# A change to a kernel

A Trainium2 kernel in raw Bass. Each change is traced through the code before it is run; then its result is given, and at the end why.

## The inputs

From the reference program:

~~~python
kernel_name = 'mk_seq_preln_d4_jaxref_r8_f6d837'
~~~

The reference program's inputs, by name, type and shape:

~~~text
L0_attn_resid_pre: float32 [1, 2048, 128]
L0_attn_W_Q: float32 [16, 128, 64]
L0_attn_b_Q: float32 [16, 64]
L0_attn_W_K: float32 [16, 128, 64]
L0_attn_b_K: float32 [16, 64]
L0_attn_W_V: float32 [16, 128, 64]
L0_attn_b_V: float32 [16, 64]
L0_attn_W_O: float32 [16, 64, 128]
L0_attn_b_O: float32 [128]
L0_attn_ln1_w: float32 [128]
L0_attn_ln1_b: float32 [128]
L0_attn_ln2_w: float32 [128]
L0_attn_ln2_b: float32 [128]
L0_ffn_w_q: float32 [128, 2048]
L0_ffn_bn_gamma: float32 [2048]
L0_ffn_bn_beta: float32 [2048]
L0_ffn_keys: float32 [8, 32, 2, 128]
L0_ffn_down_embed: float32 [1024, 128]
L0_ffn_up_embed: float32 [1024, 128]
L1_attn_w_qkv: float32 [128, 192]
L1_attn_w_o: float32 [128, 128]
L1_ffn_Wr: float32 [128, 9]
L1_ffn_Wg: float32 [9, 128, 352]
L1_ffn_Wu: float32 [9, 128, 352]
L1_ffn_Wd: float32 [9, 352, 128]
L2_attn_Wk: float32 [128, 1024]
L2_attn_Wv: float32 [128, 1024]
L2_attn_Wo: float32 [1024, 128]
L2_attn_gate: float32 [16, 2]
L2_attn_freqs: float32 [16, 64]
L2_ffn_wqkv: float32 [2, 128, 1536]
L2_ffn_q_scale: float32 [2, 64]
L2_ffn_k_scale: float32 [2, 64]
L2_ffn_wo: float32 [2, 512, 128]
L2_ffn_ln_g: float32 [2, 128]
L2_ffn_ln_b: float32 [2, 128]
L2_ffn_w1: float32 [2, 128, 682]
L2_ffn_b1: float32 [2, 682]
L2_ffn_w2: float32 [2, 341, 128]
L2_ffn_b2: float32 [2, 128]
L3_attn_W_in: float32 [128, 648]
L3_attn_conv_w: float32 [384, 16]
L3_attn_conv_b: float32 [384]
L3_attn_dt_bias: float32 [8]
L3_attn_A_log: float32 [8]
L3_attn_D: float32 [8]
L3_attn_init_states: float32 [8, 32, 64]
L3_attn_norm_w: float32 [256]
L3_attn_W_out: float32 [256, 128]
L3_attn_W_nl: float32 [128, 128]
L3_attn_b_nl: float32 [128]
L3_ffn_W_router: float32 [128, 8]
L3_ffn_b_router: float32 [8]
L3_ffn_W1: float32 [8, 128, 512]
L3_ffn_b1: float32 [8, 512]
L3_ffn_W2: float32 [8, 512, 128]
L3_ffn_b2: float32 [8, 128]
~~~

## The kernel

This version passes the check below. Parts that the changes do not touch are left out, as marked.

~~~python
import itertools
from contextlib import ExitStack, contextmanager
import concourse.bass as bass
import concourse.mybir as mybir
import numpy as np
F32 = mybir.dt.float32
BF16 = mybir.dt.bfloat16
I32 = mybir.dt.int32
U32 = mybir.dt.uint32
ALU = mybir.AluOpType
ACT = mybir.ActivationFunctionType
AX_X = mybir.AxisListType.X
P = 128
T = 2048
NT = T // P
D = 128
BANK = 512
NB = T // BANK
TPB = BANK // P
LN_EPS = 1e-5
COUNT = itertools.count()
def bcast(ap, shape):
    return ap.broadcast_to(shape)
@contextmanager
def sublayer(nc):
    sems = []
    with ExitStack() as ctx:
        class Space:
            def sb(self, name, shape, dt=F32):
                return ctx.enter_context(nc.sbuf_tensor(f"{name}_{next(COUNT)}", shape, dt))
            def ps(self, name, shape, dt=F32):
                return ctx.enter_context(nc.psum_tensor(f"{name}_{next(COUNT)}", shape, dt))
            def sem(self, name):
                s = nc.alloc_semaphore(f"{name}_{next(COUNT)}")
                sems.append(s)
                return s
# ... lines 37 to 47 left out
        def _(sync):
            sync.wait_ge(sem, 16 * count)
@scoped
def layernorm(nc, sp, K, src, dst, dstT=None, scale=None, bias=None):
# ... lines 52 to 88 left out
        def _(pe):
            for b in range(NB if dstT is not None else 0):
                pe.wait_ge(normed, (b + 1) * TPB)
                for j in range(TPB):
                    last = nc.tensor.transpose(turned[:, b, j * P:(j + 1) * P], dst[:, b * TPB + j, :], K.ident[:, :])
                last.then_inc(turned_ready, 1)
@scoped
def transpose_tokens(nc, sp, K, src, dst, scale=None, bias=None):
# ... lines 97 to 117 left out
def l0_attention(nc, X, K, W):
    H, DH = 16, 64
    DA = DH + 1
    PAIRS = H // 2
    items = [(b, h, k) for b in range(NB - 1, -1, -1) for h in range(2) for k in range(TPB * (b + 1))]
    NI = len(items)
    last_of = {(b, h): n for n, (b, h, k) in enumerate(items)}
    outputs = list(last_of)
    on_diagonal = [k >= TPB * b for b, h, k in items]
    masks_to = [sum(on_diagonal[:n + 1]) for n in range(NI)]
    def width(b, k):
        return min(BANK, (b + 1) * BANK - k * P)
    proj = [(kind, b) for b in range(NB) for kind in ("q", "V", "k", "suffix")]
    spread = {"q": {"hi": (0,), "mid": (1,)}, "k": {"hi": (0, 1), "mid": (0, 1)}}
# ... lines 132 to 148 left out
    with sublayer(nc) as sp:
# ... lines 150 to 157 left out
        wo = sp.sb("wo", [P, PAIRS, D])
# ... lines 159 to 201 left out
        prob = sp.sb("prob", [P, 3, BANK])
        zsum = sp.sb("z_sum", [P, 2, TPB, DA])
        rden = sp.sb("rden", [P, 2, TPB])
        z = sp.sb("z", [P, NT, 2 * DH])
        zT = sp.sb("zT", [P, BANK])
        psS = sp.ps("scores", [P, 3, BANK])
        psO = sp.ps("outs", [P, 2, BANK])
# ... lines 209 to 212 left out
        S = {n: sp.sem(n) for n in names}
# ... lines 214 to 230 left out
            def _(pool):
                nc.gpsimd.memset(later[:, NT - 1, :], 0.0)
                for h in range(2):
                    nc.gpsimd.tensor_copy(sufN[:, :, h, DH:DA], behind[:, :].unsqueeze(2))
        with nc.Block() as block:
            @block.gpsimd
            def _(pool):
                for i, t in enumerate(range(NT - 2, -1, -1)):
                    if i >= 1:
                        pool.wait_ge(S["later_step"], i)
                    nc.gpsimd.tensor_tensor(later[:, t, :], later[:, t + 1, :], x[:, t + 1, :], ALU.add).then_inc(S["later_step"], 1)
# ... lines 242 to 259 left out
            def _(dve):
                for n in range(2 * NB):
                    b = n if n < NB else 2 * NB - 1 - n
                    dve.wait_ge(S["ring_ready"], n + 1)
                    nc.vector.tensor_copy((xT if n < NB else xsufT)[:, b * BANK:(b + 1) * BANK], psR[:, n % 3, :]).then_inc(S["dve_used"], 1)
        def heads_pass(pair, nxt, do_b, do_a):
# ... lines 266 to 277 left out
            def spread_block(copy, u, part, src, done):
                kind, b = u
# ... lines 280 to 283 left out
            with nc.Block() as block:
                @block.tensor
                def _(pe):
                    def qk(n):
# ... lines 288 to 293 left out
                    def pv(n):
# ... lines 295 to 308 left out
                    def unit(u):
                        n, kind, b, ps = number[u], u[0], u[-1], bank(u)
# ... lines 311 to 354 left out
                def _(act):
# ... lines 356 to 365 left out
                    def copy_out(u):
                        kind, b, ps = u[0], u[-1], bank(u)
# ... lines 368 to 406 left out
                def _(pool):
# ... lines 408 to 411 left out
                    for s in range(len(steps)):
                        if do_b and s < NI and on_diagonal[s]:
                            pool.wait_ge(S["exp_done"], s + 1)
                            v = prob[:, s % 3, 0:P]
                            nc.gpsimd.affine_select(out=v, in_=v, compare_op=ALU.is_ge, fill=0.0, base=0, pattern=[[1, P]],
                                                    channel_multiplier=-1).then_inc(S["mask_done"], 1)
                @block.sync
                def _(sync):
                    if do_a:
                        for h in range(2):
                            wait_read(sync, ("row", h))
                            sync.dma_start(qN[DH:DA, h, :], nmaxT[:, h, :]).then_inc(S["row_moved"], 16)
                @block.vector
                def _(dve):
                    def read(u):
                        kind, b, ps = u[0], u[-1], bank(u)
# ... lines 428 to 517 left out
def l0_experts(nc, X, K, W):
    H, KD, NK, TOP = 8, 128, 32, 8
    C = 2 * H
    EC = NK * NK // P
    with sublayer(nc) as sp:
        xn = sp.sb("xn", [P, NT, D])
# ... lines 524 to 529 left out
        G = sp.sb("gelu_hidden", [P, EC, T])
# ... lines 531 to 548 left out
    ps = sp.ps("hidden", [P, 8, BANK])
# ... lines 550 to 553 left out
        def _(pe):
            for n in range(EC * NB):
                if n >= 8:
                    pe.wait_ge(gelu_done, n - 7)
                nc.tensor.matmul(ps[:, n % 8, :], downT[:, (n // NB) * P:(n // NB + 1) * P], xT[:, (n % NB) * BANK:(n % NB + 1) * BANK],
                                 start=True, stop=True).then_inc(hidden_ready, 1)
        @block.scalar
        def _(act):
            for n in range(EC * NB):
                act.wait_ge(hidden_ready, n + 1)
                nc.scalar.activation(G[:, n // NB, (n % NB) * BANK:(n % NB + 1) * BANK], ps[:, n % 8, :], ACT.Gelu_apprx_tanh).then_inc(gelu_done, 1)
@scoped
def l0_queries(nc, sp, K, wq_all, xT, keysT, bn, sim, C, NK):
    U = P // NK
# ... lines 568 to 578 left out
    S = {n: sp.sem(n) for n in ("wq_ready keys_ready q_ready stats_ready mv_ready std_ready rstd_ready a_ready ma_ready b_ready q_normed "
                                "sim_ready sim_copied turned").split()}
    with nc.Block() as block:
        @block.gpsimd
        def _(pool):
            nc.gpsimd.memset(kw[:, :, :], 0.0)
# ... lines 585 to 587 left out
            def _(pool):
                for i in range(U):
                    nc.gpsimd.tensor_copy(wq[:, i * P:(i + 1) * P], wq_all[:, bass.ds(c4 * (U * P) + i * P, P)]).then_inc(S["wq_ready"], 1)
                for i in range(U):
                    nc.gpsimd.tensor_copy(kw[:, i, i * NK:(i + 1) * NK], keysT[:, bass.ds(c4 * U + i, 1), :].rearrange("p a n -> p (a n)")).then_inc(S["keys_ready"], 1)
# ... lines 593 to 650 left out
def l0_select(nc, sp, X, K, sim, G, up, H, NK, TOP, EC):
    U = 8
    RING = 3
    simt = sp.sb("sim_tile", [P, 2, 2 * H, NK])
    top = sp.sb("top_keys", [P, 2 * H, TOP])
    pairs = sp.sb("pair_sums", [P, H, TOP, TOP])
# ... lines 657 to 662 left out
    sums = sp.sb("all_sums", [P, RING, NK * NK])
# ... lines 664 to 668 left out
    psY = sp.ps("out", [P, BANK])
    names = ("tile_ready top_ready pairs_ready best_ready shifted_ready exp8_ready z_ready rz_ready diag_ready "
             "sums_ready exps_ready picked_ready added weighted_ready out_ready y_added").split()
    S = {n: sp.sem(n) for n in names}
    with nc.Fori(0, NT // U) as t4:
        with nc.Block() as block:
# ... lines 675 to 686 left out
            def _(act):
# ... lines 688 to 694 left out
                for n in range(U * H):
# ... lines 696 to 702 left out
                    if n >= RING:
                        act.wait_ge(S["added"], n - RING + 1)
                    nc.scalar.activation(diag[:, n % RING, :], K.ident[:, :], ACT.Identity, scale=rz[:, u % 2, h:h + 1]).then_inc(S["diag_ready"], 1)
# ... lines 706 to 710 left out
            def _(dve):
# ... lines 712 to 715 left out
                def pair_sums(u):
                    dve.wait_ge(S["top_ready"], 2 * H * (u + 1))
                    nc.vector.tensor_tensor(pairs[:, :, :, :], bcast(top[:, 0:H, :].unsqueeze(3), [P, H, TOP, TOP]),
                                            bcast(top[:, H:2 * H, :].unsqueeze(2), [P, H, TOP, TOP]), ALU.add).then_inc(S["pairs_ready"], 1)
# ... lines 720 to 728 left out
                def one_over_sums(u):
# ... lines 730 to 732 left out
                    nc.vector.reciprocal(rz[:, u % 2, :], z[:, :]).then_inc(S["rz_ready"], 1)
                def weigh(u):
                    dve.wait_ge(S["added"], (u + 1) * H)
                    nc.vector.tensor_tensor(weighted[:, :, :], psW[:, u % 2, :, :].rearrange("p b (c n) -> p (b c) n", n=P),
                                            G[:, :, bass.ds((t4 * U + u) * P, P)], ALU.mult).then_inc(S["weighted_ready"], 1)
                def add_out(u):
                    dve.wait_ge(S["out_ready"], u + 1)
                    xt = X[:, bass.ds(t4 * U + u, 1), :].rearrange("p a n -> p (a n)")
                    nc.vector.tensor_tensor(xt, xt, psY[:, 0:D], ALU.add).then_inc(S["y_added"], 1)
# ... lines 742 to 746 left out
                for n in range(U * H):
                    u, h = n // H, n % H
                    dve.wait_ge(S["exps_ready"], n + 1)
                    if n >= RING:
                        dve.wait_ge(S["added"], n - RING + 1)
                    nc.vector.scalar_tensor_tensor(out=picked[:, n % RING, :], in0=sums[:, n % RING, :], scalar=best[:, u % 2, h, TOP - 1:TOP],
                                                   in1=exps[:, n % RING, :], op0=ALU.is_ge, op1=ALU.mult).then_inc(S["picked_ready"], 1)
# ... lines 754 to 769 left out
            def _(pe):
                def out(u):
                    pe.wait_ge(S["weighted_ready"], u + 1)
                    if u >= 1:
                        pe.wait_ge(S["y_added"], u)
                    for e in range(EC):
                        last = nc.tensor.matmul(psY[:, 0:D], weighted[:, e, :], up[:, e, :], start=(e == 0), stop=(e == EC - 1))
                    last.then_inc(S["out_ready"], 1)
                for n in range(U * H):
# ... lines 779 to 781 left out
                    for e in range(EC):
                        last = nc.tensor.matmul(psW[:, u % 2, e // TPB, (e % TPB) * P:(e % TPB + 1) * P], picked[:, n % RING, e * P:(e + 1) * P],
                                                diag[:, n % RING, :], start=(h == 0 and e % TPB == 0), stop=(h == H - 1), skip_group_check=True)
                    last.then_inc(S["added"], 1)
                    if h == 1 and u >= 1:
                        out(u - 1)
                out(U - 1)
        nc.gpsimd.sem_clear(sem_range(S))
        nc.all_engine_barrier()
def l1_attention(nc, X, K, W):
    H, G, HD = 16, 4, 8
# ... lines 793 to 804 stand in the diff
    ZT = sp.sb("ZT", [P, T])
    psY = sp.ps("y", [P, 2, BANK])
    w_loaded = sp.sem("w_loaded")
    y_ready = sp.sem("y_ready")
    y_added = sp.sem("y_added")
    transpose_tokens(nc, K, Z, ZT)
    with nc.Block() as block:
        @block.sync
        def _(sync):
            sync.dma_start(w[:, :], w_dram).then_inc(w_loaded, 16)
        @block.tensor
        def _(pe):
            pe.wait_ge(w_loaded, 16)
            for b in range(NB):
                if b >= 2:
                    pe.wait_ge(y_added, b - 1)
                for j in range(TPB):
                    t = b * TPB + j
                    last = nc.tensor.matmul(psY[:, b % 2, j * D:(j + 1) * D], ZT[:, t * P:(t + 1) * P], w[:, :], start=True, stop=True)
                last.then_inc(y_ready, 1)
        @block.vector
        def _(dve):
            for b in range(NB):
                dve.wait_ge(y_ready, b + 1)
                xb = X[:, b * TPB:(b + 1) * TPB, :].rearrange("p t d -> p (t d)")
                nc.vector.tensor_tensor(xb, xb, psY[:, b % 2, :], ALU.add).then_inc(y_added, 1)
@scoped
def l1_qkv(nc, sp, X, K, W, QS, KS, V, xn, H, G, HD):
    N = H + G
    HALF = HD // 2
    xT = sp.sb("xT", [P, T])
    layernorm(nc, K, X, xn, xT)
    w = sp.sb("w_qkv", [P, (N + G) * HD])
    trig = sp.sb("rope", [P, 2, NT, HALF])
    qk = sp.sb("qk", [P, NT, N, HD])
    sq = sp.sb("squares", [P, NT, N, HD])
    nrm = sp.sb("norms", [P, 2, NT * N])
    rot = sp.sb("rotated", [P, NT, N, HD])
    parts = sp.sb("parts", [P, 3, NT * N, HD], BF16)
    stack = sp.sb("stack", [P, NT * N, 9, HD], BF16)
    tmp = stack[:, 0:2 * NT * N // 9 + 1, :, :].rearrange("p a i d -> p (a i d)")[:, 0:2 * NT * N * HD].bitcast(F32).rearrange(
        "p (t n d) -> p t n d", t=NT, n=N)
    identb = sp.sb("identb", [P, P], BF16)
    psP = sp.ps("qkv", [P, 4, BANK])
    psT = sp.ps("turned", [72, 4, 2 * BANK], BF16)
    names = ("loaded qkv_ready qkv_copied sq_ready ss_ready nrm_ready eps_added rn_ready normed "
             "c_ready s_ready rotated part1 rest1 part2 rest2 part3 stacked identb_ready turned_ready dve_copied act_copied").split()
    S = {n: sp.sem(n) for n in names}
    with nc.Block() as block:
        @block.sync
        def _(sync):
            sync.dma_start(w[:, :], W["L1_attn_w_qkv"]).then_inc(S["loaded"], 16)
            sync.dma_start(trig[:, :, :, :], W["rope8"]).then_inc(S["loaded"], 16)
        @block.tensor
        def _(pe):
            pe.wait_ge(S["loaded"], 32)
            WD = (N + G) * HD
# ... lines 862 to 870 left out
            st = stack[:, :, :, :].rearrange("p (t n) i d -> p t n (i d)", n=N)
            for n in range(2 * N):
# ... lines 873 to 877 left out
        def stack_out(n):
            h, half = n // 2, n % 2
            return (QS[:, h, half * 1024:(half + 1) * 1024] if h < H else KS[:, h - H, half * 1024:(half + 1) * 1024])
        def stack_views(i, t):
            part = parts[:, i, :, :].rearrange("p (t n) d -> p t n d", n=N)[:, t, :, :]
            to = stack[:, :, :, :].rearrange("p (t n) i d -> p t n i d", n=N)[:, t, :, :, :]
            return ((to[:, 0:H, 3 * i:3 * i + 3, :], bcast(part[:, 0:H, :].unsqueeze(2), [P, H, 3, HD])),
                    (to[:, H:N, i:9:3, :], bcast(part[:, H:N, :].unsqueeze(2), [P, G, 3, HD])))
        @block.scalar
        def _(act):
            for n in range(NT // 2):
                act.wait_ge(S["qkv_ready"], n + 1)
                src = psP[:, n % 4, 0:2 * (N + G) * HD].rearrange("p (t c) -> p t c", t=2)
                nc.scalar.copy(qk[:, 2 * n:2 * n + 2, :, :].rearrange("p t n d -> p t (n d)"), src[:, :, 0:N * HD]).then_inc(S["qkv_copied"], 1)
                nc.scalar.copy(V[:, 2 * n:2 * n + 2, :, :], src[:, :, N * HD:].rearrange("p t (g d) -> p t g d", d=HD)).then_inc(S["qkv_copied"], 1)
# ... lines 893 to 900 left out
            for n in range(1, 2 * N, 2):
# ... lines 902 to 904 left out
        def _(pool):
            nc.gpsimd.tensor_copy(identb[:, :], K.ident[:, :]).then_inc(S["identb_ready"], 1)
        @block.vector
        def _(dve):
            dve.wait_ge(S["qkv_copied"], NT)
            flat = "p t n d -> p (t n d)"
            nc.vector.tensor_tensor(sq[:, :, :, :].rearrange(flat), qk[:, :, :, :].rearrange(flat), qk[:, :, :, :].rearrange(flat), ALU.mult).then_inc(S["sq_ready"], 1)
# ... lines 912 to 916 left out
            nc.vector.reciprocal(nrm[:, 1, :], nrm[:, 0, :]).then_inc(S["rn_ready"], 1)
            dve.wait_ge(S["rn_ready"], 1)
            nc.vector.tensor_tensor(sq[:, :, :, :].rearrange("p t n d -> p (t n) d"), qk[:, :, :, :].rearrange("p t n d -> p (t n) d"),
                                    bcast(nrm[:, 1, :].unsqueeze(2), [P, NT * N, HD]), ALU.mult).then_inc(S["normed"], 1)
            dve.wait_ge(S["normed"], 1)
            dve.wait_ge(S["loaded"], 32)
            sh = [P, NT, N, HALF]
            cos, sin = (bcast(trig[:, i, :, :].unsqueeze(2), sh) for i in range(2))
            x1, x2 = sq[:, :, :, 0:HALF], sq[:, :, :, HALF:HD]
            nc.vector.tensor_tensor(rot[:, :, :, 0:HALF], x1, cos, ALU.mult).then_inc(S["c_ready"], 1)
            nc.vector.tensor_tensor(rot[:, :, :, HALF:HD], x2, cos, ALU.mult).then_inc(S["c_ready"], 1)
            nc.vector.tensor_tensor(tmp[:, :, :, 0:HALF], x2, sin, ALU.mult).then_inc(S["s_ready"], 1)
            nc.vector.tensor_tensor(tmp[:, :, :, HALF:HD], x1, sin, ALU.mult).then_inc(S["s_ready"], 1)
            dve.wait_ge(S["c_ready"], 2)
            dve.wait_ge(S["s_ready"], 2)
            nc.vector.tensor_tensor(qk[:, :, :, 0:HALF], rot[:, :, :, 0:HALF], tmp[:, :, :, 0:HALF], ALU.subtract).then_inc(S["rotated"], 1)
            nc.vector.tensor_tensor(qk[:, :, :, HALF:HD], rot[:, :, :, HALF:HD], tmp[:, :, :, HALF:HD], ALU.add).then_inc(S["rotated"], 1)
            dve.wait_ge(S["rotated"], 2)
            v, rest = qk[:, :, :, :].rearrange(flat), rot[:, :, :, :].rearrange(flat)
# ... lines 936 to 941 left out
            dve.wait_ge(S["part2"], 1)
            nc.vector.tensor_tensor(v, rest, part[1], ALU.subtract).then_inc(S["rest2"], 1)
            dve.wait_ge(S["rest2"], 1)
            nc.vector.tensor_copy(part[2], v).then_inc(S["part3"], 1)
            dve.wait_ge(S["part3"], 1)
            for t in range(NT):
                for out, src in stack_views(2, t):
                    last = nc.vector.tensor_copy(out, src)
            last.then_inc(S["stacked"], 1)
            for n in range(0, 2 * N, 2):
# ... lines 952 to 1077 stand in the diff
    br = sp.sb("b_router", [P, E])
    logit = sp.sb("logits", [P, NT, E])
    best = sp.sb("best", [P, NT, 8])
    ex = sp.sb("exp_logits", [P, NT, E])
    zz = sp.sb("z", [P, 2, NT])
    ps = sp.ps("logits", [P, NT, 16])
    S = {n: sp.sem(n) for n in "loaded logits_ready copied best_ready shifted exp_done masked sum_ready rz_ready".split()}
    with nc.Block() as block:
        @block.sync
        def _(sync):
            sync.dma_start(wr[:, :], wr_dram).then_inc(S["loaded"], 16)
            if br_dram is not None:
                sync.dma_start(br[:, :], br_dram.partition_broadcast(P)).then_inc(S["loaded"], 16)
        @block.tensor
        def _(pe):
            pe.wait_ge(S["loaded"], 16 if br_dram is None else 32)
            for t in range(NT):
                last = nc.tensor.matmul(ps[:, t, 0:E], xT[:, t * P:(t + 1) * P], wr[:, :], start=True, stop=True)
            last.then_inc(S["logits_ready"], 1)
        @block.vector
        def _(dve):
# ... lines 1099 to 1101 left out
            else:
                dve.wait_ge(S["loaded"], 32)
                nc.vector.tensor_tensor(logit[:, :, :], ps[:, :, 0:E], bcast(br[:, :].unsqueeze(1), [P, NT, E]), ALU.add).then_inc(S["copied"], 1)
# ... lines 1105 to 1111 left out
            dve.wait_ge(S["exp_done"], 1)
# ... lines 1113 to 1116 left out
            nc.vector.reciprocal(zz[:, 1, :], zz[:, 0, :]).then_inc(S["rz_ready"], 1)
            dve.wait_ge(S["rz_ready"], 1)
            nc.vector.tensor_tensor(cw[:, :, :], cw[:, :, :], bcast(zz[:, 1, :].unsqueeze(2), [P, NT, E]), ALU.mult)
        @block.scalar
        def _(act):
            act.wait_ge(S["shifted"], 1)
            nc.scalar.activation(ex[:, :, :], ex[:, :, :], ACT.Exp).then_inc(S["exp_done"], 1)
def load_experts(nc, sp, E, F, up_drams, down_dram, b1_dram=None):
# ... lines 1125 to 1141 left out
def expert_mlps(nc, sp, X, K, xT, cw, E, U, F, weights):
# ... lines 1143 to 1153 left out
    psY = sp.ps("y", [P, 2, BANK])
    S = {n: sp.sem(n) for n in "w_ready gu_ready silu_done sig_done hid_done y_ready y_added".split()}
# ... lines 1156 to 1163 left out
            def _(pool):
                for u in range(U):
                    nc.gpsimd.tensor_copy(w1[:, u, :, :], w1_all[:, :, bass.ds((eu * U + u) * F, F)]).then_inc(S["w_ready"], 1)
# ... lines 1167 to 1230 left out
def l1_experts(nc, X, K, W):
    E, F = 9, 352
    with sublayer(nc) as sp:
        xn = sp.sb("xn", [P, NT, D])
# ... lines 1235 to 1240 left out
def l3_experts(nc, X, K, W):
    E, F = 8, 512
    with sublayer(nc) as sp:
        xn = sp.sb("xn", [P, NT, D])
# ... lines 1245 to 1252 left out
            def _(dve):
                nc.vector.memset(xn[:, :, E:], 0.0)
                nc.vector.tensor_copy(xn[:, :, 0:E], cw[:, :, :])
        project_add(nc, K, xn, W["L3_ffn_b2"], X)
def l2_attention(nc, X, K, W):
    with sublayer(nc) as sp:
        xn = sp.sb("xn", [P, NT, D])
# ... lines 1260 to 1263 left out
def l2_memories(nc, sp, X, K, W, xT, Y):
    C = 8
# ... lines 1266 to 1276 left out
    wo = sp.sb("wo", [P, C, D])
    U = 4
    N = U * NB
# ... lines 1280 to 1289 left out
    psY = sp.ps("y", [P, 4, BANK])
# ... lines 1291 to 1294 left out
    S = {n: sp.sem(n) for n in names}
# ... lines 1296 to 1298 left out
        def _(sync):
            sync.dma_start(gate[:, :, :], W["L2_attn_gate"]).then_inc(loaded, 16)
            sync.dma_start(freq[:, :], W["L2_attn_freqs"]).then_inc(loaded, 16)
            sync.dma_start(rs[:, :], W["rsqrt_t"]).then_inc(loaded, 16)
            sync.dma_start(wo[:, :, :], W["L2_attn_Wo"].rearrange("(c f) n -> f c n", f=P)).then_inc(loaded, 16)
            sync.wait_ge(loaded, 64)
# ... lines 1305 to 1313 left out
        def _(dve):
            nc.vector.memset(consts[:, 0:1], ROUND)
            nc.vector.memset(consts[:, 1:2], float(np.pi / 2))
            nc.vector.memset(cs[1][0][:, 0:1], 0.0)
            nc.vector.memset(cs[1][1][:, 0:1], 0.0)
            nc.vector.memset(Y[:, :, :], 0.0)
# ... lines 1320 to 1324 left out
            def _(sync):
                sync.dma_start(wk[:, :], W["L2_attn_Wk"][:, bass.ds(cu * (U * P), U * P)]).then_inc(S["w_loaded"], 16)
                sync.dma_start(wv[:, :], W["L2_attn_Wv"][:, bass.ds(cu * (U * P), U * P)]).then_inc(S["w_loaded"], 16)
# ... lines 1328 to 1401 left out
                def add(b):
                    dve.wait_ge(S["y_ready"], N - NB + b + 1)
                    yb = Y[:, b * TPB:(b + 1) * TPB, :].rearrange("p t n -> p (t n)")
                    nc.vector.tensor_tensor(yb, yb, psY[:, b, :], ALU.add)
# ... lines 1406 to 1440 left out
        def _(dve):
            for t in range(NT):
                nc.vector.scalar_tensor_tensor(out=X[:, t, :], in0=Y[:, t, :], scalar=rs[:, t:t + 1], in1=X[:, t, :], op0=ALU.mult, op1=ALU.add)
# ... lines 1444 to 1450 left out
        def _(sync):
            sync.dma_start(dst[1:P, :, HF:D], src[0:P - 1, :, HF:D]).then_inc(shifted, 16)
            sync.dma_start(dst[0:1, 1:NT, HF:D], src[P - 1:P, 0:NT - 1, HF:D]).then_inc(shifted, 16)
            sync.wait_ge(shifted, 32)
        @block.vector
        def _(dve):
            nc.vector.memset(dst[0:1, 0, HF:D], 0.0)
        @block.scalar
        def _(act):
            nc.scalar.copy(dst[:, :, 0:HF], src[:, :, 0:HF])
# ... lines 1461 to 1467 left out
        def _(pe):
            for b in range(NB):
                for j in range(TPB):
                    last = nc.tensor.transpose(turned[:, b, j * P:(j + 1) * P], src[:, b * TPB + j, :], K.ident[:, :])
                last.then_inc(turned_ready, 1)
        @block.vector
        def _(dve):
            nc.vector.memset(dst[HF:D, 0:1], 0.0)
            for b in range(0, NB, 2):
                dve.wait_ge(turned_ready, b + 1)
                nc.vector.tensor_copy(dst[0:HF, b * BANK:(b + 1) * BANK], turned[0:HF, b, :])
                nc.vector.tensor_copy(dst[HF:D, b * BANK + 1:(b + 1) * BANK + 1], turned[HF:D, b, :])
        @block.scalar
        def _(act):
            for b in range(1, NB, 2):
                act.wait_ge(turned_ready, b + 1)
                nc.scalar.copy(dst[0:HF, b * BANK:(b + 1) * BANK], turned[0:HF, b, :])
                nc.scalar.copy(dst[HF:D, b * BANK + 1:(b + 1) * BANK + 1], turned[HF:D, b, :])
def l2_transformer(nc, X, K, W):
    DEPTH = 2
    with sublayer(nc) as sp:
        Y = sp.sb("y", [P, NT, D])
        layernorm(nc, K, X, Y)
        with nc.Fori(0, DEPTH) as l:
            with sublayer(nc) as inner:
                qT = inner.sb("qT", [P, 4, T])
                kT = inner.sb("kT", [P, 4, T])
                V = inner.sb("V", [P, NT, 512])
# ... lines 1496 to 1501 left out
            def _(dve):
                nc.vector.tensor_tensor(X[:, :, :], X[:, :, :], Y[:, :, :], ALU.add)
@scoped
def l2_qkv(nc, sp, K, W, l, Y, qT, kT, V, rn):
# ... lines 1506 to 1512 left out
    ss = sp.sb("sums", [P, 3, 2, 16])
    RING = 3
# ... lines 1515 to 1518 left out
    S = {n: sp.sem(n) for n in names}
# ... lines 1520 to 1611 left out
def l2_window_attention(nc, sp, K, W, l, Y, qT, kT, V, rn):
    DH, H = 64, 8
    KW = P + 64
    LOW = -3.0e38
    wo = sp.sb("wo", [P, 4, D])
# ... lines 1617 to 1621 left out
    rden = sp.sb("rden", [P, 2, H])
    prob = sp.sb("prob", [P, 2, H, 2 * P])
    probT = sp.sb("probT", [P, 2, 2 * H, P])
    z = sp.sb("z", [P, 2, H, DH])
    zT = sp.sb("zT", [P, 4, P])
    psS = sp.ps("scores", [P, 4, BANK])
    psT = sp.ps("turned", [P, 2, BANK])
    psZ = sp.ps("z", [P, BANK])
    psO = sp.ps("zT_and_out", [P, BANK])
    names = ("loaded mask_ready zeroed qk_done masked max_ready nb_ready exp_done trans_done dve_evac act_evac pv_done rden_ready z_ready "
             "zt_done zt_evac out_done out_added").split()
    S = {n: sp.sem(n) for n in names}
    head = [2 * (m % 4) + m // 4 for m in range(H)]
    with nc.Block() as block:
        @block.sync
        def _(sync):
            sync.dma_start(wo[:, :, :], W["L2_ffn_wo"][bass.ds(l, 1), :, :].rearrange("a (c f) n -> f (a c) n", f=P)).then_inc(S["loaded"], 16)
        @block.gpsimd
        def _(pool):
# ... lines 1641 to 1643 left out
            nc.gpsimd.affine_select(out=mask[:, :, :], in_=mask[:, :, :], compare_op=ALU.is_ge, fill=LOW, base=0,
                                    pattern=[[0, 2], [1, KW]], channel_multiplier=-1).then_inc(S["zeroed"], 1)
            pool.wait_ge(S["zeroed"], 3)
            nc.gpsimd.affine_select(out=mask[:, :, :], in_=mask[:, :, :], compare_op=ALU.is_ge, fill=LOW, base=64,
                                    pattern=[[0, 2], [-1, KW]], channel_multiplier=1).then_inc(S["zeroed"], 1)
# ... lines 1649 to 1689 left out
            def project(t):
                pe.wait_ge(S["zt_evac"], t + 1)
                for j in range(4):
                    last = nc.tensor.matmul(psO[:, 0:D], zT[:, j, :], wo[:, j, :], start=(j == 0), stop=(j == 3))
                last.then_inc(S["out_done"], 1)
# ... lines 1695 to 1806 left out
    psY = sp.ps("y", [P, 2, BANK])
    S = {n: sp.sem(n) for n in "ag_ready gelu_done hid_done y_ready b2_added y_added".split()}
# ... lines 1809 to 1847 left out
                nc.vector.tensor_tensor(yb, yb, psY[:, b % 2, :].rearrange("p (t n) -> p t n", n=D), ALU.add).then_inc(S["y_added"], 1)
# ... lines 1849 to 1858 left out
def l3_mixer(nc, X, K, W):
    DI, NS, NH, HD = 256, 64, 8, 32
    with sublayer(nc) as sp:
        xn = sp.sb("xn", [P, NT, D])
# ... lines 1863 to 1882 left out
                def _(dve):
                    nc.vector.tensor_tensor(Yo[:, 0:NT // 2, :], Yo[:, 0:NT // 2, :], gate[:, 0:NT // 2, :], ALU.mult)
                @block.gpsimd
                def _(pool):
                    nc.gpsimd.tensor_tensor(Yo[:, NT // 2:, :], Yo[:, NT // 2:, :], gate[:, NT // 2:, :], ALU.mult)
        Z = sp.sb("squashed", [P, NT, D])
# ... lines 1889 to 1894 left out
            def _(sync):
                sync.dma_start(rows[:, :], W["L3_attn_b_nl"].partition_broadcast(P)).then_inc(loaded, 16)
            @block.vector
            def _(dve):
                nc.vector.tensor_tensor(X[:, :, :], X[:, :, :], xn[:, :, :], ALU.add).then_inc(added, 1)
                dve.wait_ge(added, 1)
                dve.wait_ge(loaded, 16)
                nc.vector.tensor_tensor(X[:, :, :], X[:, :, :], bcast(rows[:, :].unsqueeze(1), [P, NT, D]), ALU.add)
        project_add(nc, K, Z, W["L3_attn_W_nl"], X)
@scoped
def l3_gate_dt(nc, sp, K, W, xT, w_in, gate, dt, a, NH):
# ... lines 1906 to 1908 left out
    N = NT * NH
# ... lines 1910 to 1912 left out
    psD = sp.ps("dt", [P, BANK])
    S = {n: sp.sem(n) for n in "loaded z_ready sig_done gate_done d_ready raw_ready abs_done u_done expA_done step".split()}
    with nc.Block() as block:
        @block.sync
        def _(sync):
            sync.dma_start(w_in[:, :], W["L3_attn_W_in"]).then_inc(S["loaded"], 16)
            sync.dma_start(rows[:, 0, :], W["L3_attn_dt_bias"].partition_broadcast(P)).then_inc(S["loaded"], 16)
            sync.dma_start(rows[:, 1, :], W["L3_attn_A_log"].partition_broadcast(P)).then_inc(S["loaded"], 16)
# ... lines 1921 to 1947 left out
        def _(dve):
# ... lines 1949 to 1953 left out
            V = nc.vector
# ... lines 1955 to 1995 left out
    S = {n: sp.sem(n) for n in "loaded padded proj_ready act_copied dve_copied diag_ready conv_ready sig_done silu_done tap bc_sig c1_sig".split()}
# ... lines 1997 to 1999 left out
        def _(sync):
            sync.dma_start(cw[:, :, :], W["L3_attn_conv_w"].rearrange("(c p) k -> p c k", p=P)).then_inc(S["loaded"], 16)
            sync.dma_start(cb[:, :], W["L3_attn_conv_b"]).then_inc(S["loaded"], 16)
# ... lines 2003 to 2074 left out
def l3_turn(nc, sp, K, xc, xs, Bt, CT):
    NS = 64
    ps = sp.ps("turned", [P, 2, BANK])
    S = {n: sp.sem(n) for n in "c_moved turned copied".split()}
    with nc.Block() as block:
        @block.sync
        def _(sync):
            sync.dma_start(CT[:, :], xc[2][NS:P, :]).then_inc(S["c_moved"], 16)
            sync.wait_ge(S["c_moved"], 16)
# ... lines 2084 to 2092 left out
        def _(dve):
            for t in range(NT):
                dve.wait_ge(S["turned"], t + 1)
                nc.vector.tensor_copy(xs[:, t, :], ps[:, t % 2, 0:256]).then_inc(S["copied"], 1)
                nc.vector.tensor_copy(Bt[:, t, :], ps[:, t % 2, 256:256 + NS]).then_inc(S["copied"], 1)
@scoped
def l3_scan(nc, sp, K, W, dt, a, xs, Bt, BC, CT, Y, NS, NH, HD):
    DI = NH * HD
    after = sp.sb("after", [P, P])
    drow = sp.sb("D", [P, NH])
# ... lines 2103 to 2115 left out
    psD = sp.ps("within", [P, BANK])
    psO = sp.ps("from_state", [P, BANK])
    psS = sp.ps("state", [P, BANK])
    names = ("loaded after_ready aU_ready xdt_ready skip_ready seg_ready g_ready e_done small_exp gm_ready mt_ready xw_ready within_ready off_ready "
             "state_ready off_scaled off_added within_added decayed updated").split()
    S = {n: sp.sem(n) for n in names}
    heads = "p (h d) -> p h d"
    with nc.Block() as block:
        @block.sync
        def _(sync):
            sync.dma_start(drow[:, :], W["L3_attn_D"].partition_broadcast(P)).then_inc(S["loaded"], 16)
            sync.dma_start(state[:, 0, :], W["L3_attn_init_states"]).then_inc(S["loaded"], 16)
        @block.gpsimd
        def _(pool):
            nc.gpsimd.affine_select(out=after[:, :], in_=K.ones[:, :], compare_op=ALU.is_gt, fill=0.0, base=0, pattern=[[-1, P]],
                                    channel_multiplier=1).then_inc(S["after_ready"], 1)
# ... lines 2132 to 2145 left out
        def _(pe):
            pe.wait_ge(S["after_ready"], 1)
            pe.wait_ge(S["loaded"], 32)
            def sums(q):
# ... lines 2150 to 2225 left out
def l3_out(nc, sp, K, W, Y, Z):
    DI = 256
    wo = sp.sb("w_out", [P, 2, D])
# ... lines 2229 to 2236 left out
    psY = sp.ps("y", [P, 2, BANK])
    def block_of(b):
        return slice(b * BANK, (b + 1) * BANK)
    S = {n: sp.sem(n) for n in "loaded ms_ready root_ready r_ready turned copied y_ready y_scaled sq_done sqrt_done recip_done".split()}
    with nc.Block() as block:
        @block.sync
        def _(sync):
            sync.dma_start(wo[:, :, :], W["L3_attn_W_out"].rearrange("(c f) n -> f c n", f=P)).then_inc(S["loaded"], 16)
            sync.dma_start(nw[:, :], W["L3_attn_norm_w"]).then_inc(S["loaded"], 16)
# ... lines 2246 to 2283 left out
        def _(dve):
            def squash(b):
# ... lines 2286 to 2288 left out
                tiles = slice(b * TPB, (b + 1) * TPB)
# ... lines 2290 to 2304 left out
def shape_constants():
# ... lines 2306 to 2313 left out
    base = (half + f(0.4 * 64)) / f(1.4 * 64)
    scale = base[None, :] ** ((pos - f(T // 2)) / f(32))[:, None]
    fr, scale = np.concatenate([fr, fr], 1), np.concatenate([scale, scale], 1)
# ... lines 2317 to 2340 left out
def sem_range(S):
    nums = sorted(s.num for s in S.values())
    assert nums[-1] - nums[0] == len(nums) - 1
    return range(nums[0], nums[-1] + 1)
def build_constants(nc, ctx):
    K = Constants()
    K.ident = ctx.enter_context(nc.sbuf_tensor("ident", [P, P], F32))
    K.ones = ctx.enter_context(nc.sbuf_tensor("ones", [P, P], F32))
    K.causal_q = ctx.enter_context(nc.sbuf_tensor("causal_q", [P, P], F32))
    K.causal_k = ctx.enter_context(nc.sbuf_tensor("causal_k", [P, P], F32))
    K.eps = ctx.enter_context(nc.sbuf_tensor("eps", [P, 1], F32))
    filled = nc.alloc_semaphore("constants_filled")
    with nc.Block() as block:
        @block.gpsimd
        def _(pool):
# ... lines 2356 to 2359 left out
            nc.gpsimd.affine_select(out=K.ident[:, :], in_=K.ident[:, :], compare_op=ALU.not_equal, fill=1.0, base=0,
                                    pattern=[[-1, P]], channel_multiplier=1)
            nc.gpsimd.affine_select(out=K.causal_q[:, :], in_=K.ones[:, :], compare_op=ALU.is_ge, fill=0.0, base=0,
                                    pattern=[[-1, P]], channel_multiplier=1)
            nc.gpsimd.affine_select(out=K.causal_k[:, :], in_=K.ones[:, :], compare_op=ALU.is_ge, fill=0.0, base=0,
                                    pattern=[[1, P]], channel_multiplier=-1)
# ... lines 2366 to 2368 left out
        X = ctx.enter_context(nc.sbuf_tensor("X", [P, NT, D], F32))
        K = build_constants(nc, ctx)
# ... lines 2371 to 2373 left out
            def _(sync):
                sync.dma_start(X[:, :, :], W["L0_attn_resid_pre"].rearrange("b (t p) d -> p (b t) d", p=P)).then_inc(x_moved, 16)
                sync.wait_ge(x_moved, 16)
# ... lines 2377 to 2380 left out
            def _(sync):
                sync.dma_start(out.rearrange("b (t p) d -> p (b t) d", p=P), X[:, :, :]).then_inc(x_moved, 16)
                sync.wait_ge(x_moved, 32)
def kernel(**inputs):
    import concourse.bacc as _bacc
    from concourse.bass_utils import run_bass_kernel_spmd as _run
    nc = _bacc.Bacc("TRN2", target_bir_lowering=False, num_devices=1)
    arrays, W = {}, {}
    for name in list(inputs):
        a = np.ascontiguousarray(LAYOUT[name](np.asarray(inputs[name])) if name in LAYOUT else inputs[name])
        arrays[f"in_{name}"] = a
        W[name] = nc.dram_tensor(f"in_{name}", a.shape, mybir.dt.from_np(a.dtype), kind="ExternalInput").ap()
# ... lines 2393 to 2398 stand in the diff
    out = nc.dram_tensor("out_0", (1, T, D), F32, kind="ExternalOutput").ap()
    program(nc, W, out)
    r = _run(nc, [arrays], core_ids=[0])
    return r.results[0]["out_0"]
~~~

## The check

Each version is built for the chip and then run in the instruction-level simulator with its race detector on. The run must end, and the outputs must be finite and agree with the reference within bounds. A version can fail by a data race, a semaphore race, a deadlock, NaN or inf, wrong values, a read of memory that it has not written, or a refusal by the build. The simulator fills memory that was never written with NaN and refuses most reads of bytes that still belong to an earlier tile.

## Change 1, to the kernel above

~~~diff
--- before.py
+++ after.py
@@ -793,12 +793,20 @@
     with sublayer(nc) as sp:
         QS = sp.sb("q_stackT", [72, H, T], BF16)
         KS = sp.sb("k_stackT", [72, G, T], BF16)
-        V = sp.sb("v", [P, NT, G, HD])
-        xn = sp.sb("xn", [P, NT, D])
-        l1_qkv(nc, X, K, W, QS, KS, V, xn, H, G, HD)
-        ZT = sp.sb("zT", [H // G * HD, G, T])
-        l1_core(nc, QS, KS, V, ZT, K, H, G, HD)
-        l1_project(nc, ZT, W, X, G)
+        V = sp.sb("v_and_ones", [P, NT, G, P // G])
+        wo = sp.sb("w_o_rows", [P, G, D])
+        wo_loaded = sp.sem("w_o_loaded")
+        with nc.Block() as block:
+            @block.sync
+            def _(sync):
+                sync.dma_start(wo[:, :, :], W["l1_w_o"]).then_inc(wo_loaded, 16)
+            @block.gpsimd
+            def _(pool):
+                nc.gpsimd.memset(V[:, :, :, :], 1.0)
+        with sublayer(nc) as inner:
+            xn = inner.sb("xn", [P, NT, D])
+            l1_qkv(nc, X, K, W, QS, KS, V[:, :, :, 0:HD], xn, H, G, HD)
+        l1_core(nc, QS, KS, V, wo, wo_loaded, X, K, H, G, HD)
 @scoped
 def project_add(nc, sp, K, Z, w_dram, X):
     w = sp.sb("w", [P, D])
@@ -952,126 +960,124 @@
                 dve.wait_ge(S["turned_ready"], n + 1)
                 nc.vector.tensor_copy(stack_out(n), psT[:, n % 4, :]).then_inc(S["dve_copied"], 1)
 @scoped
-def l1_core(nc, sp, QS, KS, V, ZT, K, H, G, HD):
+def l1_core(nc, sp, QS, KS, V, wo, wo_loaded, X, K, H, G, HD):
     HPG = H // G
-    GW = HPG * HD
-    prob = sp.sb("prob", [P, 3, 2 * BANK])
-    VW = sp.sb("v_weights", [P, NT, HPG, 2 * GW])
-    rden = sp.sb("rden", [GW, 2, BANK])
+    Q = P // HPG
+    RING = 6
+    prob = sp.sb("prob", [P, RING, 2 * BANK])
+    spread = sp.sb("spread_sums", [P, HPG, Q])
+    zs = sp.sb("z_sums", [P, BANK])
+    rden = sp.sb("rden", [P, BANK])
+    ZT = sp.sb("zT", [P, 2, G, BANK])
     psS = sp.ps("scores", [P, 3, 2 * BANK])
-    psO = sp.ps("outs", [2 * GW, 2, BANK])
-    items = []
-    for b in range(NB):
-        for j in range(HPG):
-            for i in range(2 * b):
-                items.append((b, j, [(2 * i, 0, BANK), (2 * i + 1, BANK, BANK)]))
-            items.append((b, j, [(TPB * b, 0, BANK), (TPB * b + 1, BANK, 3 * P)]))
-            items.append((b, j, [(TPB * b + 2, 0, 2 * P), (TPB * b + 3, 2 * P, P)]))
-    diagonal = [tiles[0][0] >= TPB * b for b, j, tiles in items]
-    masks_to = [sum(diagonal[:n + 1]) for n in range(len(items))]
-    last_of = {b: n for n, (b, j, tiles) in enumerate(items)}
-    names = "v_set v_placed qk_done exp_done mask_done pv_done rden_ready z_done".split()
+    psO = sp.ps("outs", [P, BANK])
+    psD = sp.ps("sums_and_y", [P, BANK])
+    groups = [(b, g) for b in range(NB) for g in range(G)]
+    pairs = [(b, g, t) for b, g in groups for t in range(TPB * (b + 1))]
+    last_of = {(b, g): m for m, (b, g, t) in enumerate(pairs)}
+    diagonal = [t >= TPB * b for b, g, t in pairs]
+    masks_to = [2 * sum(diagonal[:m + 1]) for m in range(len(pairs))]
+    LAG = 2
+    names = "spread_set qk_done exp_done mask_done pv_done z_copied den_ready rden_ready z_done y_ready y_added".split()
     S = {n: sp.sem(n) for n in names}
+    def width(b, t):
+        return min(BANK, (b + 1) * BANK - t * P)
     with nc.Block() as block:
+        @block.tensor
+        def _(pe):
+            def qk(m):
+                b, g, t = pairs[m]
+                w = width(b, t)
+                for i in range(2):
+                    n = 2 * m + i
+                    if n >= 3:
+                        pe.wait_ge(S["exp_done"], n - 2)
+                    for j in range(2):
+                        last = nc.tensor.matmul(psS[:, n % 3, j * BANK:j * BANK + w], KS[:, g, t * P:(t + 1) * P],
+                                                QS[:, g * HPG + 2 * i + j, (b + 1) * BANK - w:(b + 1) * BANK], start=True, stop=True)
+                    last.then_inc(S["qk_done"], 1)
+            def pv(m):
+                b, g, t = pairs[m]
+                w = width(b, t)
+                if t == 0 and m > 0:
+                    pe.wait_ge(S["z_copied"], groups.index((b, g)))
+                if diagonal[m]:
+                    pe.wait_ge(S["mask_done"], masks_to[m])
+                else:
+                    pe.wait_ge(S["exp_done"], 2 * m + 2)
+                for h in range(HPG):
+                    n = 2 * m + h // 2
+                    last = nc.tensor.matmul(psO[h * Q:(h + 1) * Q, BANK - w:BANK], V[:, t, g, :], prob[:, n % RING, h % 2 * BANK:h % 2 * BANK + w],
+                                            start=(t == 0), stop=(t == TPB * b + TPB - 1), skip_group_check=True)
+                last.then_inc(S["pv_done"], 1)
+            def sums(k):
+                if k == 0:
+                    pe.wait_ge(S["spread_set"], 2)
+                elif k % G == 0:
+                    pe.wait_ge(S["y_added"], k // G)
+                else:
+                    pe.wait_ge(S["rden_ready"], k)
+                pe.wait_ge(S["z_copied"], k + 1)
+                nc.tensor.matmul(psD[:, :], spread[:, :, :].rearrange("p h d -> p (h d)"), zs[:, :], start=True, stop=True).then_inc(S["den_ready"], 1)
+            def project(b):
+                if b == 0:
+                    pe.wait_ge(wo_loaded, 16)
+                pe.wait_ge(S["z_done"], G * (b + 1))
+                for j in range(TPB):
+                    for g in range(G):
+                        last = nc.tensor.matmul(psD[:, j * D:(j + 1) * D], ZT[:, b % 2, g, j * P:(j + 1) * P], wo[:, g, :], start=(g == 0), stop=(g == G - 1))
+                last.then_inc(S["y_ready"], 1)
+            after = {last_of[bg] + LAG + 1: k for k, bg in enumerate(groups)}
+            for s in range(len(pairs) + 2 * LAG + 4):
+                if s < len(pairs):
+                    qk(s)
+                if s in after:
+                    sums(after[s])
+                if 0 <= s - LAG < len(pairs):
+                    pv(s - LAG)
+                if s - 3 in after and after[s - 3] % G == G - 1:
+                    project(after[s - 3] // G)
+        @block.scalar
+        def _(act):
+            for n in range(2 * len(pairs)):
+                b, g, t = pairs[n // 2]
+                w = width(b, t)
+                act.wait_ge(S["qk_done"], n + 1)
+                if n >= RING:
+                    act.wait_ge(S["pv_done"], (n - RING) // 2 + 1)
+                two = "p (j c) -> p j c"
+                nc.scalar.activation(prob[:, n % RING, :].rearrange(two, j=2)[:, :, 0:w], psS[:, n % 3, :].rearrange(two, j=2)[:, :, 0:w], ACT.Exp,
+                                     scale=HD ** -0.5).then_inc(S["exp_done"], 1)
         @block.gpsimd
         def _(pool):
-            nc.gpsimd.memset(VW[:, :, :, :], 0.0).then_inc(S["v_set"], 1)
-            pool.wait_ge(S["v_set"], 1)
-            for j in range(HPG):
-                nc.gpsimd.memset(VW[:, :, j, GW + j * HD:GW + (j + 1) * HD], 1.0)
-    with nc.Fori(0, G) as g:
-        with nc.Block() as block:
-            @block.tensor
-            def _(pe):
-                def qk(n):
-                    b, j, tiles = items[n]
-                    if n >= 3:
-                        pe.wait_ge(S["exp_done"], n - 2)
-                    for t, col, w in tiles:
-                        last = nc.tensor.matmul(psS[:, n % 3, col:col + w], KS[:, bass.ds(g, 1), t * P:(t + 1) * P].rearrange("p a n -> p (a n)"),
-                                                QS[:, bass.ds(g * HPG + j, 1), (b + 1) * BANK - w:(b + 1) * BANK].rearrange("p a n -> p (a n)"),
-                                                start=True, stop=True)
-                    last.then_inc(S["qk_done"], 1)
-                def pv(n):
-                    b, j, tiles = items[n]
-                    if n == 0:
-                        pe.wait_ge(S["v_placed"], HPG)
-                    if j == 0 and tiles[0][0] == 0 and b >= 2:
-                        pe.wait_ge(S["z_done"], b - 1)
-                    if diagonal[n]:
-                        pe.wait_ge(S["mask_done"], masks_to[n])
-                    else:
-                        pe.wait_ge(S["exp_done"], n + 1)
-                    for t, col, w in tiles:
-                        last = nc.tensor.matmul(psO[:, b % 2, BANK - w:BANK], VW[:, t, j, :], prob[:, n % 3, col:col + w],
-                                                start=(j == 0 and t == 0), stop=(j == HPG - 1 and t == TPB * b + TPB - 1), skip_group_check=True)
-                    last.then_inc(S["pv_done"], 1)
-                for s in range(len(items) + 2):
-                    if s < len(items):
-                        qk(s)
-                    if s >= 2:
-                        pv(s - 2)
-            @block.scalar
-            def _(act):
-                for n, (b, j, tiles) in enumerate(items):
-                    act.wait_ge(S["qk_done"], n + 1)
-                    if n >= 3:
-                        act.wait_ge(S["pv_done"], n - 2)
-                    w = tiles[1][1] + tiles[1][2]
-                    nc.scalar.activation(prob[:, n % 3, 0:w], psS[:, n % 3, 0:w], ACT.Exp, scale=HD ** -0.5).then_inc(S["exp_done"], 1)
-            @block.gpsimd
-            def _(pool):
-                for n, (b, j, tiles) in enumerate(items):
-                    if diagonal[n]:
-                        pool.wait_ge(S["exp_done"], n + 1)
-                        d = tiles[1][1]
-                        v = prob[:, n % 3, 0:2 * d].rearrange("p (a c) -> p a c", a=2)[:, :, 0:P]
-                        nc.gpsimd.tensor_tensor(v, v, bcast(K.causal_k[:, :].unsqueeze(1), [P, 2, P]), ALU.mult).then_inc(S["mask_done"], 1)
-            @block.vector
-            def _(dve):
-                for j in range(HPG):
-                    nc.vector.tensor_copy(VW[:, :, j, j * HD:(j + 1) * HD], V[:, :, bass.ds(g, 1), :].rearrange("p t a n -> p t (a n)")).then_inc(S["v_placed"], 1)
-                for b in range(NB):
-                    dve.wait_ge(S["pv_done"], last_of[b] + 1)
-                    nc.vector.reciprocal(rden[:, b % 2, :], psO[GW:2 * GW, b % 2, :]).then_inc(S["rden_ready"], 1)
-                    dve.wait_ge(S["rden_ready"], b + 1)
-                    nc.vector.tensor_tensor(ZT[:, bass.ds(g, 1), b * BANK:(b + 1) * BANK].rearrange("p a n -> p (a n)"), psO[0:GW, b % 2, :], rden[:, b % 2, :],
-                                            ALU.mult).then_inc(S["z_done"], 1)
-        nc.gpsimd.sem_clear(sem_range(S))
-        nc.all_engine_barrier()
-@scoped
-def l1_project(nc, sp, ZT, W, X, G):
-    GW = D // G
-    w = sp.sb("w_o", [P, D])
-    Z = sp.sb("zT_all", [P, T])
-    psY = sp.ps("y", [P, 2, BANK])
-    w_loaded = sp.sem("w_loaded")
-    z_moved = sp.sem("z_moved")
-    y_ready = sp.sem("y_ready")
-    y_added = sp.sem("y_added")
-    with nc.Block() as block:
-        @block.sync
-        def _(sync):
-            for g in range(G):
-                sync.dma_start(Z[g * GW:(g + 1) * GW, :], ZT[:, g, :]).then_inc(z_moved, 16)
-            sync.dma_start(w[:, :], W["L1_attn_w_o"]).then_inc(w_loaded, 16)
-        @block.tensor
-        def _(pe):
-            pe.wait_ge(w_loaded, 16)
-            pe.wait_ge(z_moved, 16 * G)
-            for b in range(NB):
-                if b >= 2:
-                    pe.wait_ge(y_added, b - 1)
-                for j in range(TPB):
-                    t = b * TPB + j
-                    last = nc.tensor.matmul(psY[:, b % 2, j * D:(j + 1) * D], Z[:, t * P:(t + 1) * P], w[:, :], start=True, stop=True)
-                last.then_inc(y_ready, 1)
+            nc.gpsimd.memset(spread[:, :, :], 0.0).then_inc(S["spread_set"], 1)
+            pool.wait_ge(S["spread_set"], 1)
+            nc.gpsimd.affine_select(out=spread[:, :, :], in_=spread[:, :, :], compare_op=ALU.not_equal, fill=1.0, base=-HD,
+                                    pattern=[[-Q, HPG], [0, Q]], channel_multiplier=1).then_inc(S["spread_set"], 1)
+            for n in range(2 * len(pairs)):
+                if diagonal[n // 2]:
+                    pool.wait_ge(S["exp_done"], n + 1)
+                    v = prob[:, n % RING, :].rearrange("p (j c) -> p j c", j=2)[:, :, 0:P]
+                    nc.gpsimd.tensor_tensor(v, v, bcast(K.causal_k[:, :].unsqueeze(1), [P, 2, P]), ALU.mult).then_inc(S["mask_done"], 1)
         @block.vector
         def _(dve):
-            for b in range(NB):
-                dve.wait_ge(y_ready, b + 1)
-                xb = X[:, b * TPB:(b + 1) * TPB, :].rearrange("p t d -> p (t d)")
-                nc.vector.tensor_tensor(xb, xb, psY[:, b % 2, :], ALU.add).then_inc(y_added, 1)
+            for k, (b, g) in enumerate(groups):
+                dve.wait_ge(S["pv_done"], last_of[b, g] + 1)
+                if k >= 1:
+                    dve.wait_ge(S["den_ready"], k)
+                    dve.wait_ge(S["z_done"], k)
+                nc.vector.tensor_copy(zs[:, :], psO[:, :]).then_inc(S["z_copied"], 1)
+                if g == 0 and b >= 1:
+                    add(dve, b - 1)
+                dve.wait_ge(S["den_ready"], k + 1)
+                nc.vector.reciprocal(rden[:, :], psD[:, :]).then_inc(S["rden_ready"], 1)
+                dve.wait_ge(S["rden_ready"], k + 1)
+                nc.vector.tensor_tensor(ZT[:, b % 2, g, :], zs[:, :], rden[:, :], ALU.mult).then_inc(S["z_done"], 1)
+            add(dve, NB - 1)
+        def add(dve, b):
+            dve.wait_ge(S["y_ready"], b + 1)
+            xb = X[:, b * TPB:(b + 1) * TPB, :].rearrange("p t d -> p (t d)")
+            nc.vector.tensor_tensor(xb, xb, psD[:, :], ALU.add).then_inc(S["y_added"], 1)
 @scoped
 def route_top2(nc, sp, K, xT, wr_dram, br_dram, E, cw):
     wr = sp.sb("w_router", [P, E])
@@ -2393,6 +2399,10 @@
     for name, a in shape_constants().items():
         arrays[f"const_{name}"] = a
         W[name] = nc.dram_tensor(f"const_{name}", a.shape, mybir.dt.from_np(a.dtype), kind="ExternalInput").ap()
+    w_o = np.zeros((P, 4, D), np.float32)
+    w_o.reshape(4, 32, 4, D)[:, 0:8] = np.asarray(inputs["L1_attn_w_o"]).reshape(4, 4, 8, D).transpose(1, 2, 0, 3)
+    arrays["in_l1_w_o"] = w_o
+    W["l1_w_o"] = nc.dram_tensor("in_l1_w_o", w_o.shape, F32, kind="ExternalInput").ap()
     ln = np.ascontiguousarray(np.stack([inputs["L2_ffn_ln_g"], inputs["L2_ffn_ln_b"]], axis=2))
     arrays["in_l2_ln"] = ln
     W["l2_ln"] = nc.dram_tensor("in_l2_ln", ln.shape, F32, kind="ExternalInput").ap()
~~~

### Trace

1. The diff, hunk by hunk.
 - `l1_attention`: `V` goes from `[P, NT, G, HD]` to `[P, NT, G, P // G]`. It adds `wo [P, G, D]`, the semaphore `wo_loaded`, and a Block with a DMA and a GpSimd memset of `V`. `xn` moves into a nested `sublayer`, `l1_qkv` gets the view `V[:, :, :, 0:HD]`, and `ZT` and `l1_project` go.
 - `l1_core`: rewritten without the `Fori`. Buffers are `prob` (ring 6), `spread`, `zs`, `rden`, `ZT [P, 2, G, BANK]`, with PSUM `psS` (6 banks), `psO` (1) and `psD` (1), and 11 semaphores.
 - `l1_project`: removed; its work becomes `project` and `add`.
 - `kernel`: a new host array `in_l1_w_o` and `W["l1_w_o"]`, shape `(128, 4, 128)`.

2. New operands and their writers. With H=16, G=4, HD=8: HPG=4 and Q=32. `V` is set to 1.0 throughout, then ScalarE in `l1_qkv` overwrites columns 0..7 of each 32. The memset is in an earlier Block than those copies. The Block's exit code is not printed, but `build_constants` likewise fills `K.ident` in one Block for later ones. The host array matches `wo[:, :, :]`: row 32h+d holds the weights of head (g,h), rows 8..31 of each quadrant are zero. `pe.wait_ge(wo_loaded, 16)` waits for the full count, which the Trainium skill's DMA page requires.

3. Space while `l1_qkv` runs. `QS`, `KS`, `V`, `wo` are held by the outer `sublayer`, `xn` by the inner one, and `l1_qkv` allocates on top. Do the 6 KiB added to `V` and 2 KiB for `wo` fit? In bytes per partition:
 - `X` 16·128·4 = 8192; four `[P, P]` F32 constants 2048; `eps` at least 4. Subtotal 10244.
 - `QS` 16·2048·2 = 65536; `KS` 4·2048·2 = 16384. Subtotal 92164. Having only 72 partitions saves nothing, since the bytes are reserved on all 128.
 - `V` 16·4·32·4 = 8192; `wo` 4·128·4 = 2048. Subtotal 102404.
 - `xn` 8192; `xT` 8192. Subtotal 118788.
 - `w_qkv` 24·8·4 = 768; `trig` 2·16·4·4 = 512. Subtotal 120068.
 - `qk`, `sq`, `rot`: each 16·20·8·4 = 10240, together 30720. Subtotal 150788.
 - `nrm` 2·320·4 = 2560; `parts` 3·320·8·2 = 15360. Subtotal 168708.
 - `stack` 320·9·8·2 = 46080; `identb` 128·2 = 256. Total 215044.
`tmp` is a view of `stack` and adds nothing. The temporaries of `layernorm` are not counted.

4. Against the limit. The Trainium skill's SBUF page gives 224 KiB active per partition less 16 KiB for DMA descriptor scratch, about 208 KiB usable: 212992 bytes. The total exceeds it by 2052 bytes.
Cross-check on the passing version: `V` was 16·4·8·4 = 2048 and `wo` was absent, so its total was 215044 − 6144 − 2048 = 206852, which is 6140 below the limit. The growth is 8192. The old version fits and the new one does not.

5. Does the nested sublayer relieve this? `with sublayer(nc) as inner:` closes after `l1_qkv` returns, so `xn` is still live at the peak. `layernorm(nc, K, X, xn, xT)` writes it inside `l1_qkv`. The release helps only `l1_core`. The declarations from `xT` through `identb` are all printed and each is entered into the scope's `ExitStack`, so none is freed before the scope ends. The suspicion stands.

6. Space in `l1_core`. `prob` is 6·1024·4 = 24576, `ZT` 2·4·512·4 = 16384, `spread` 512, `zs` and `rden` 2048 each. On top of 102404 this is far below the limit. PSUM is 6+1+1 = 8 banks, which fits exactly.

7. Score and probability rings. `qk(m)` for n=3 waits exp_done ≥ 1, which frees slot 0 of `psS`. ScalarE at n=6 waits pv_done ≥ 1; PE issues `pv(0)` at s=2, before `qk(3)`. At s=4, n=9 waits exp_done ≥ 7, which needs exp 6 and hence pv_done ≥ 1, already issued. No cycle.
Widths: b=0 gives 512, 384, 256, 128, and t=0 always covers 512, so `start=(t == 0)` covers the bank. The four heads write different quadrants, whose zero regions are separate by the PSUM page. Mask columns 0..127 start at t·P, the diagonal block. `masks_to` counts two per diagonal pair, as GpSimd increments.

8. `psO`, `zs`, `psD`. `last_of` for the first groups is 3, 7, 11, 15; sums run at s=6, 10, 14, 18 and `project(0)` at s=21. `pv(4)` at s=6 waits z_copied ≥ 1, and DVE copies after pv_done ≥ 4, issued at s=5. `sums(1)` waits rden_ready ≥ 1, so `psD` has been read. `sums(4)` at s=26 waits y_added ≥ 1; DVE runs `add(0)` after copying group 4 (pv_done 24, s=25), and y_ready comes from s=21. `zs` is rewritten only after den_ready ≥ k and z_done ≥ k. The last project falls at L+5, inside `range(L + 8)`. These orders close.

9. Values. `spread` is 1 where p = 8+32h, a ones row, so `psD` holds each head's denominator on its 32 rows. Those sums are positive, and the extra rows of `ZT` meet zero rows of `wo`.

10. `add` is defined after the `@block.vector` function that calls it. If the decorator runs the body at once, the name is unbound; if the body is deferred it is bound. The Block code is not printed, so this stays undecided, and it too would stop the build.

11. Weighing. The SBUF overflow comes from printed shapes, does not depend on schedule, and is met at allocation in `l1_qkv`, before `l1_core` is built. The possible unbound `add` ranks second. The synchronisation and arithmetic of the new core closed. The forecast is that the build refuses the kernel for lack of SBUF space, about 2 KiB per partition too much; the remaining doubt is the exact size of the reserved scratch.

Verdict before the run: the build refuses it (chance of passing: 14 in 100).

### Result

The version was refused by the build.

~~~text
AssertionError: ran out of SBUF while allocating tensor stack_200 (dt.bfloat16[128, 320, 9, 8]); need 46080B, have 44096B (base=185248, top=229344)
  line 808, in l1_attention: l1_qkv(nc, X, K, W, QS, KS, V[:, :, :, 0:HD], xn, H, G, HD)
  line 43, in run: f(nc, sp, *args)
  line 852, in l1_qkv: stack = sp.sb("stack", [P, NT * N, 9, HD], BF16)
  line 30, in sb: return ctx.enter_context(nc.sbuf_tensor(f"{name}_{next(COUNT)}", shape, dt))
~~~

## Trying a fix

Steps 3 and 4 found it: `stack_200` needs 46080 bytes and has 44096, and `identb` then needs 256, so 2240 must go. Keeping `V` narrow during `l1_qkv` frees 6144; the ones are added afterwards. Step 10's open question about `add` is closed by defining it first.

~~~diff
--- before.py
+++ after.py
@@ -794,5 +794,5 @@
         QS = sp.sb("q_stackT", [72, H, T], BF16)
         KS = sp.sb("k_stackT", [72, G, T], BF16)
-        V = sp.sb("v_and_ones", [P, NT, G, P // G])
+        V = sp.sb("v", [P, NT, G, HD])
         wo = sp.sb("w_o_rows", [P, G, D])
         wo_loaded = sp.sem("w_o_loaded")
@@ -801,11 +801,16 @@
             def _(sync):
                 sync.dma_start(wo[:, :, :], W["l1_w_o"]).then_inc(wo_loaded, 16)
+        with sublayer(nc) as inner:
+            xn = inner.sb("xn", [P, NT, D])
+            l1_qkv(nc, X, K, W, QS, KS, V, xn, H, G, HD)
+        V1 = sp.sb("v_and_ones", [P, NT, G, P // G])
+        with nc.Block() as block:
             @block.gpsimd
             def _(pool):
-                nc.gpsimd.memset(V[:, :, :, :], 1.0)
-        with sublayer(nc) as inner:
-            xn = inner.sb("xn", [P, NT, D])
-            l1_qkv(nc, X, K, W, QS, KS, V[:, :, :, 0:HD], xn, H, G, HD)
-        l1_core(nc, QS, KS, V, wo, wo_loaded, X, K, H, G, HD)
+                nc.gpsimd.memset(V1[:, :, :, HD:], 1.0)
+            @block.vector
+            def _(dve):
+                nc.vector.tensor_copy(V1[:, :, :, 0:HD], V[:, :, :, :])
+        l1_core(nc, QS, KS, V1, wo, wo_loaded, X, K, H, G, HD)
 @scoped
 def project_add(nc, sp, K, Z, w_dram, X):
@@ -1060,4 +1065,8 @@
                     v = prob[:, n % RING, :].rearrange("p (j c) -> p j c", j=2)[:, :, 0:P]
                     nc.gpsimd.tensor_tensor(v, v, bcast(K.causal_k[:, :].unsqueeze(1), [P, 2, P]), ALU.mult).then_inc(S["mask_done"], 1)
+        def add(dve, b):
+            dve.wait_ge(S["y_ready"], b + 1)
+            xb = X[:, b * TPB:(b + 1) * TPB, :].rearrange("p t d -> p (t d)")
+            nc.vector.tensor_tensor(xb, xb, psD[:, :], ALU.add).then_inc(S["y_added"], 1)
         @block.vector
         def _(dve):
@@ -1075,8 +1084,4 @@
                 nc.vector.tensor_tensor(ZT[:, b % 2, g, :], zs[:, :], rden[:, :], ALU.mult).then_inc(S["z_done"], 1)
             add(dve, NB - 1)
-        def add(dve, b):
-            dve.wait_ge(S["y_ready"], b + 1)
-            xb = X[:, b * TPB:(b + 1) * TPB, :].rearrange("p t d -> p (t d)")
-            nc.vector.tensor_tensor(xb, xb, psD[:, :], ALU.add).then_inc(S["y_added"], 1)
 @scoped
 def route_top2(nc, sp, K, xT, wr_dram, br_dram, E, cw):
~~~

The base before `stack` falls from 185248 to 179104, leaving 50240 bytes for the 46336 of `stack` and `identb`. `V1` takes space only after `xn` is released. Its two writers touch disjoint columns, and their Block ends before `l1_core` reads them. The new core has never run, so a fault in its waits, or in the `wo` load that crosses Blocks, could still appear; steps 7 to 9 found none. Chance of passing: 84 in 100.

The patched version passed the check.

The run confirms that the narrow `V` brings `l1_qkv` within SBUF and that the new core passes the check; the patched version was not run on a chip. The patch cures the fault for the check. It gives up little: an extra Block with a copy, and 2048 bytes for `V` beside `V1`. Moving `add` was not tested alone, so step 10's question is avoided, not closed. That `V1` is complete before `l1_core` reads it, and `V` before the copy reads it, rests on the Block's exit code, which is not printed; the pass agrees with it. No other place needs mending.

## Why change 1 failed

The rule, which the message states, is that an allocation must fit between base and top. Buffers that a caller holds count in the callee's peak. Before the change, the narrow `V` and the absence of `wo` put the base at 185248 − 8192 = 177056, so 52288 bytes were free at the `stack` line and both `stack` and `identb` fitted.

On a chip. The build refuses this version, so no program exists and nothing reaches a chip.

The trace in hindsight. Steps 3 and 4 decided it, and both hold: the byte sum overflowed the Trainium skill's roughly 208 KiB. Without `identb` the trace's sum reaches 214788, 1796 over its limit, where the allocator was 1984 short. The 188 bytes between are 32, by which top lies below 229376, and 156 that the sum lacks, if the 16384 of scratch lie below the base. Step 5 holds too: `xn` was still held at `stack`.

Step 10 rested on unprinted Block code and stays open: the first run stopped earlier, and the patched version defines `add` before its caller. The ring, PSUM and value arguments of steps 7 to 9 agree with the pass, for the patch moves `add` and leaves the text of those lines as it was.

To carry over. When a change widens or adds a buffer in an outer scope, add up every buffer still live at the peak of the inner function, including those an intermediate scope frees only after it returns, against the allocator's limit.
